# Start-up order of the first pair's stores and loads, placement of the fourth pair's first gathers, and order of the first activations

A Trainium2 kernel in raw Bass, reviewed for correctness before it was run.

## The reference

~~~python
import numpy as np
import jax
import jax.numpy as jnp
def _softmax(x, axis=-1):
    return jax.nn.softmax(x, axis=axis)
def _gelu(x):
    return jax.nn.gelu(x, approximate=True)
def _silu(x):
    return jax.nn.silu(x)
def _sigmoid(x):
    return jax.nn.sigmoid(x)
def _layernorm(x, axis=-1, eps=1e-05):
    m = jnp.mean(x, axis=axis, keepdims=True)
    v = jnp.var(x, axis=axis, keepdims=True)
    return (x - m) / jnp.sqrt(v + eps)
def _scatter_add(tgt, idx, src, axis=0):
    return tgt.at[idx].add(src)
def _segment_sum(src, seg, n):
    return jax.ops.segment_sum(src, seg, n)
kernel_name = 'mk_dlrm_tower_d1_rec_r8_ea4f64'
def setup_inputs(seed: int=0):
    np.random.seed(seed)
    _w = jnp.asarray
    def _rec_inputs():
        import jax
        import jax.numpy as jnp
        _tk = jax.random.key(seed)
        dense_ctx = jax.random.normal(jax.random.fold_in(_tk, 190), (1024, 16), jnp.float32)
        ids = jnp.stack([jax.random.randint(jax.random.fold_in(_tk, 200 + f), (1024,), 0, v, jnp.int32) for f, v in enumerate([1000, 12500, 125000, 12500, 125000, 1250, 1000, 1000, 1250, 125000, 1000, 12500, 125000, 125000, 1000, 1250, 125000, 12500, 125000, 12500, 1000, 12500, 125000, 125000, 125000, 1000, 125000, 1000, 1250, 1000, 125000, 12500])], axis=1)
        tbl_0 = 0.05 * jax.random.normal(jax.random.fold_in(_tk, 500 + 0), (1000, 16), jnp.float32)
        tbl_1 = 0.05 * jax.random.normal(jax.random.fold_in(_tk, 500 + 1), (12500, 16), jnp.float32)
        tbl_2 = 0.05 * jax.random.normal(jax.random.fold_in(_tk, 500 + 2), (125000, 16), jnp.float32)
        tbl_3 = 0.05 * jax.random.normal(jax.random.fold_in(_tk, 500 + 3), (12500, 16), jnp.float32)
        tbl_4 = 0.05 * jax.random.normal(jax.random.fold_in(_tk, 500 + 4), (125000, 16), jnp.float32)
        tbl_5 = 0.05 * jax.random.normal(jax.random.fold_in(_tk, 500 + 5), (1250, 16), jnp.float32)
        tbl_6 = 0.05 * jax.random.normal(jax.random.fold_in(_tk, 500 + 6), (1000, 16), jnp.float32)
        tbl_7 = 0.05 * jax.random.normal(jax.random.fold_in(_tk, 500 + 7), (1000, 16), jnp.float32)
        tbl_8 = 0.05 * jax.random.normal(jax.random.fold_in(_tk, 500 + 8), (1250, 16), jnp.float32)
        tbl_9 = 0.05 * jax.random.normal(jax.random.fold_in(_tk, 500 + 9), (125000, 16), jnp.float32)
        tbl_10 = 0.05 * jax.random.normal(jax.random.fold_in(_tk, 500 + 10), (1000, 16), jnp.float32)
        tbl_11 = 0.05 * jax.random.normal(jax.random.fold_in(_tk, 500 + 11), (12500, 16), jnp.float32)
        tbl_12 = 0.05 * jax.random.normal(jax.random.fold_in(_tk, 500 + 12), (125000, 16), jnp.float32)
        tbl_13 = 0.05 * jax.random.normal(jax.random.fold_in(_tk, 500 + 13), (125000, 16), jnp.float32)
        tbl_14 = 0.05 * jax.random.normal(jax.random.fold_in(_tk, 500 + 14), (1000, 16), jnp.float32)
        tbl_15 = 0.05 * jax.random.normal(jax.random.fold_in(_tk, 500 + 15), (1250, 16), jnp.float32)
        tbl_16 = 0.05 * jax.random.normal(jax.random.fold_in(_tk, 500 + 16), (125000, 16), jnp.float32)
        tbl_17 = 0.05 * jax.random.normal(jax.random.fold_in(_tk, 500 + 17), (12500, 16), jnp.float32)
        tbl_18 = 0.05 * jax.random.normal(jax.random.fold_in(_tk, 500 + 18), (125000, 16), jnp.float32)
        tbl_19 = 0.05 * jax.random.normal(jax.random.fold_in(_tk, 500 + 19), (12500, 16), jnp.float32)
        tbl_20 = 0.05 * jax.random.normal(jax.random.fold_in(_tk, 500 + 20), (1000, 16), jnp.float32)
        tbl_21 = 0.05 * jax.random.normal(jax.random.fold_in(_tk, 500 + 21), (12500, 16), jnp.float32)
        tbl_22 = 0.05 * jax.random.normal(jax.random.fold_in(_tk, 500 + 22), (125000, 16), jnp.float32)
        tbl_23 = 0.05 * jax.random.normal(jax.random.fold_in(_tk, 500 + 23), (125000, 16), jnp.float32)
        tbl_24 = 0.05 * jax.random.normal(jax.random.fold_in(_tk, 500 + 24), (125000, 16), jnp.float32)
        tbl_25 = 0.05 * jax.random.normal(jax.random.fold_in(_tk, 500 + 25), (1000, 16), jnp.float32)
        tbl_26 = 0.05 * jax.random.normal(jax.random.fold_in(_tk, 500 + 26), (125000, 16), jnp.float32)
        tbl_27 = 0.05 * jax.random.normal(jax.random.fold_in(_tk, 500 + 27), (1000, 16), jnp.float32)
        tbl_28 = 0.05 * jax.random.normal(jax.random.fold_in(_tk, 500 + 28), (1250, 16), jnp.float32)
        tbl_29 = 0.05 * jax.random.normal(jax.random.fold_in(_tk, 500 + 29), (1000, 16), jnp.float32)
        tbl_30 = 0.05 * jax.random.normal(jax.random.fold_in(_tk, 500 + 30), (125000, 16), jnp.float32)
        tbl_31 = 0.05 * jax.random.normal(jax.random.fold_in(_tk, 500 + 31), (12500, 16), jnp.float32)
        _rk = jax.random.fold_in(_tk, 7)
        W_top1 = 0.0693375 * jax.random.normal(jax.random.fold_in(_tk, 801), (208, 512), jnp.float32)
        W_top2 = 0.0441942 * jax.random.normal(jax.random.fold_in(_tk, 802), (512, 256), jnp.float32)
        W_top3 = 0.0625 * jax.random.normal(jax.random.fold_in(_tk, 803), (256, 1), jnp.float32)
        b_top1 = jnp.zeros((512,), jnp.float32)
        b_top2 = jnp.zeros((256,), jnp.float32)
        return (dense_ctx, ids, tbl_0, tbl_1, tbl_2, tbl_3, tbl_4, tbl_5, tbl_6, tbl_7, tbl_8, tbl_9, tbl_10, tbl_11, tbl_12, tbl_13, tbl_14, tbl_15, tbl_16, tbl_17, tbl_18, tbl_19, tbl_20, tbl_21, tbl_22, tbl_23, tbl_24, tbl_25, tbl_26, tbl_27, tbl_28, tbl_29, tbl_30, tbl_31, W_top1, b_top1, W_top2, b_top2, W_top3)
    dense_ctx, ids, tbl_0, tbl_1, tbl_2, tbl_3, tbl_4, tbl_5, tbl_6, tbl_7, tbl_8, tbl_9, tbl_10, tbl_11, tbl_12, tbl_13, tbl_14, tbl_15, tbl_16, tbl_17, tbl_18, tbl_19, tbl_20, tbl_21, tbl_22, tbl_23, tbl_24, tbl_25, tbl_26, tbl_27, tbl_28, tbl_29, tbl_30, tbl_31, W_top1, b_top1, W_top2, b_top2, W_top3 = _rec_inputs()
    def _L0_rec_setup():
        import jax, jax.numpy as jnp
        import numpy as np
        B, M, D = (2048, 32, 16)
        LAYERS = [64, 64, 64]
        key = jax.random.key(seed)
        ks = jax.random.split(key, 4)
        inp = {'embeddings': jax.random.normal(ks[0], (B, M, D), dtype=jnp.float32)}
        hk_1 = M
        for i, hk in enumerate(LAYERS):
            scale = (2.0 / (M * hk_1 + hk)) ** 0.5
            inp[f'W{i}'] = jax.random.normal(ks[i + 1], (M, hk_1, hk), dtype=jnp.float32) * scale
            hk_1 = hk
        return inp
    _L0_rec_all = _L0_rec_setup()
    _L0_rec_in = {k: v for k, v in _L0_rec_all.items() if k in ('W0', 'W1', 'W2')}
    del _L0_rec_all
    return {'dense_ctx': dense_ctx, 'ids': ids, 'tbl_0': tbl_0, 'tbl_1': tbl_1, 'tbl_2': tbl_2, 'tbl_3': tbl_3, 'tbl_4': tbl_4, 'tbl_5': tbl_5, 'tbl_6': tbl_6, 'tbl_7': tbl_7, 'tbl_8': tbl_8, 'tbl_9': tbl_9, 'tbl_10': tbl_10, 'tbl_11': tbl_11, 'tbl_12': tbl_12, 'tbl_13': tbl_13, 'tbl_14': tbl_14, 'tbl_15': tbl_15, 'tbl_16': tbl_16, 'tbl_17': tbl_17, 'tbl_18': tbl_18, 'tbl_19': tbl_19, 'tbl_20': tbl_20, 'tbl_21': tbl_21, 'tbl_22': tbl_22, 'tbl_23': tbl_23, 'tbl_24': tbl_24, 'tbl_25': tbl_25, 'tbl_26': tbl_26, 'tbl_27': tbl_27, 'tbl_28': tbl_28, 'tbl_29': tbl_29, 'tbl_30': tbl_30, 'tbl_31': tbl_31, 'W_top1': W_top1, 'b_top1': b_top1, 'W_top2': W_top2, 'b_top2': b_top2, 'W_top3': W_top3, 'L0_rec_W0': _L0_rec_in['W0'], 'L0_rec_W1': _L0_rec_in['W1'], 'L0_rec_W2': _L0_rec_in['W2']}
def reference(dense_ctx, ids, tbl_0, tbl_1, tbl_2, tbl_3, tbl_4, tbl_5, tbl_6, tbl_7, tbl_8, tbl_9, tbl_10, tbl_11, tbl_12, tbl_13, tbl_14, tbl_15, tbl_16, tbl_17, tbl_18, tbl_19, tbl_20, tbl_21, tbl_22, tbl_23, tbl_24, tbl_25, tbl_26, tbl_27, tbl_28, tbl_29, tbl_30, tbl_31, W_top1, b_top1, W_top2, b_top2, W_top3, L0_rec_W0, L0_rec_W1, L0_rec_W2):
    import jax
    import jax.numpy as jnp
    def _L0_rec_ref(embeddings, W0, W1, W2):
        import jax, jax.numpy as jnp
        import numpy as np
        B, M, D = (2048, 32, 16)
        LAYERS = [64, 64, 64]
        x0 = embeddings
        xk = x0
        outs = []
        for W in (W0, W1, W2):
            xk = jax.nn.relu(jnp.einsum('bmd,bhd,mhk->bkd', x0, xk, W))
            outs.append(jnp.sum(xk, axis=2))
        return jnp.concatenate(outs, axis=1)
    e = jnp.stack([tbl_0[ids[:, 0]], tbl_1[ids[:, 1]], tbl_2[ids[:, 2]], tbl_3[ids[:, 3]], tbl_4[ids[:, 4]], tbl_5[ids[:, 5]], tbl_6[ids[:, 6]], tbl_7[ids[:, 7]], tbl_8[ids[:, 8]], tbl_9[ids[:, 9]], tbl_10[ids[:, 10]], tbl_11[ids[:, 11]], tbl_12[ids[:, 12]], tbl_13[ids[:, 13]], tbl_14[ids[:, 14]], tbl_15[ids[:, 15]], tbl_16[ids[:, 16]], tbl_17[ids[:, 17]], tbl_18[ids[:, 18]], tbl_19[ids[:, 19]], tbl_20[ids[:, 20]], tbl_21[ids[:, 21]], tbl_22[ids[:, 22]], tbl_23[ids[:, 23]], tbl_24[ids[:, 24]], tbl_25[ids[:, 25]], tbl_26[ids[:, 26]], tbl_27[ids[:, 27]], tbl_28[ids[:, 28]], tbl_29[ids[:, 29]], tbl_30[ids[:, 30]], tbl_31[ids[:, 31]]], axis=1)
    z = _L0_rec_ref(e, L0_rec_W0, L0_rec_W1, L0_rec_W2)
    z = z.reshape(z.shape[0], -1)
    h = jnp.concatenate([z, dense_ctx], axis=1)
    h = jnp.maximum(h @ W_top1 + b_top1, 0.0)
    h = jnp.maximum(h @ W_top2 + b_top2, 0.0)
    y = h @ W_top3
    return y
_drawn_inputs = setup_inputs
def setup_inputs(seed=0):
    import zlib
    import numpy as np
    out = dict(_drawn_inputs(seed))
    spreads = {'b_top1': (0.0, 2.0), 'b_top2': (0.0, 0.8)}
    factors = {'tbl_0': 8.0,
     'tbl_1': 8.0,
     'tbl_2': 8.0,
     'tbl_3': 8.0,
     'tbl_4': 8.0,
     'tbl_5': 8.0,
     'tbl_6': 8.0,
     'tbl_7': 8.0,
     'tbl_8': 8.0,
     'tbl_9': 8.0,
     'tbl_10': 8.0,
     'tbl_11': 8.0,
     'tbl_12': 8.0,
     'tbl_13': 8.0,
     'tbl_14': 8.0,
     'tbl_15': 8.0,
     'tbl_16': 8.0,
     'tbl_17': 8.0,
     'tbl_18': 8.0,
     'tbl_19': 8.0,
     'tbl_20': 8.0,
     'tbl_21': 8.0,
     'tbl_22': 8.0,
     'tbl_23': 8.0,
     'tbl_24': 8.0,
     'tbl_25': 8.0,
     'tbl_26': 8.0,
     'tbl_27': 8.0,
     'tbl_28': 8.0,
     'tbl_29': 8.0,
     'tbl_30': 8.0,
     'tbl_31': 8.0,
     'L0_rec_W0': 3.639,
     'L0_rec_W1': 8.0,
     'L0_rec_W2': 8.0,
     'dense_ctx': 7.584}
    for name, (base, spread) in spreads.items():
        noise = np.random.default_rng([zlib.crc32(name.encode()), seed]).standard_normal(out[name].shape)
        drawn = base * np.exp(spread * noise) if base else spread * noise
        out[name] = jnp.asarray(drawn.astype(out[name].dtype))
    for name, factor in factors.items():
        out[name] = (out[name] * factor).astype(out[name].dtype)
    return out
~~~

## The kernel before

This version passed the check below.

~~~python
from contextlib import ExitStack
import concourse.bass as bass
from concourse import mybir
F32 = mybir.dt.float32
I32 = mybir.dt.int32
U32 = mybir.dt.uint32
ALU = mybir.AluOpType
RELU = mybir.ActivationFunctionType.Relu
AX_X = mybir.AxisListType.X
B, M, D = 1024, 32, 16
K = 64
Q = 4
CHUNK = 512
PAIR = 2 * CHUNK
HC = CHUNK // 2
NP = B * D // PAIR
BC = CHUNK // D
GPP = 2 * BC // Q
HG = GPP // 2
LEAD = 4
T = M // Q
DVE_UNITS = 6
POOL_UNITS = 2
RING = 4
M_BUFS = 3
EDGE = 128
L0_UNITS = 2
PER_ITER = 2 * DVE_UNITS + L0_UNITS
F1, F2 = 512, 256
NCTX = 16
def build(nc, ids, limits, tables, wa, wb, w1, w2, wt1, bt1, wt2, bt2, wt3, dense, out):
    ctx = ExitStack()
    with ctx:
        def sb(name, shape, dt=F32):
            return ctx.enter_context(nc.sbuf_tensor(name, shape, dt))
        def pb(name, shape):
            return ctx.enter_context(nc.psum_tensor(name, shape, F32))
        def sem(name):
            return ctx.enter_context(nc.semaphore(name))
        x0_dram = nc.dram_tensor("x0_scratch", [NP, 2 * M, PAIR], F32).ap()
        ids_sb = sb("ids_sb", [128, NP * GPP], I32)
        lim_sb = sb("lim_sb", [128, 2])
        rows_sb = sb("rows_sb", [128, NP * GPP], U32)
        row_now = [sb(f"row_now{i}", [128, GPP], U32) for i in range(2)]
        gath = [sb(f"gath{i}", [128, GPP, D]) for i in range(2)]
        x_rep = sb("x_rep", [128, PAIR])
        x_rot = sb("x_rot", [128, 4, PAIR])
        x16 = sb("x16", [2 * M, 2, CHUNK])
        m_rep = sb("m_rep", [128, M_BUFS * T, PAIR])
        wa_sb = sb("wa_sb", [128, 5, K])
        wb_sb = sb("wb_sb", [128, 4, K])
        w0_sb = sb("w0_sb", [128, 4, K])
        w_sb = [None, sb("w1_sb", [128, 2, T, K]), sb("w2_sb", [128, 2, T, K])]
        b1_sb = sb("b1_sb", [128, F1 // 128])
        b2_sb = sb("b2_sb", [128, F2 // 128])
        wt3_sb = sb("wt3_sb", [128, F2 // 128])
        state = [sb(f"state{l}", [128, CHUNK]) for l in range(3)]
        z_sb = [sb(f"z{l}_sb", [128, NP, BC]) for l in range(3)]
        xb_pool = [sb(f"xb_pool{l}", [128, PAIR]) for l in range(2)]
        prod = sb("prod", [128, RING, 2, PAIR])
        prod16 = sb("prod16", [2 * M, CHUNK])
        prod_pool = sb("prod_pool", [128, POOL_UNITS, 2, PAIR])
        z01 = x_rot[:, 0, :]
        z2c = x_rot[0:K + NCTX, 1, :]
        wt2_sb = x_rot[:, 2, :].rearrange("p (c f) -> p c f", f=F2)
        wt1a = x_rot[:, 3, 0:F1]
        wt1b = x_rot[0:K + NCTX, 3, F1:2 * F1]
        h1 = prod[:, 0:2, :, :].rearrange("p a b c -> p (a b) c")
        h2 = prod[:, 2, :, :]
        y_sb = prod[0:1, 3, 0, :]
        rep = [pb(f"rep{v}", [128, PAIR]) for v in range(2)]
        acc = [[pb("acc0", [128, CHUNK])] * 2, [pb(f"acc1_{i}", [128, CHUNK]) for i in range(2)],
               [pb("acc2", [128, CHUNK])] * 2]
        acc_first = [acc[0][0], acc[2][0]]
        top = [rep[0][:, 0:CHUNK], rep[0][:, CHUNK:PAIR], rep[1][:, 0:CHUNK], rep[1][:, CHUNK:PAIR]]
        ids_in = sem("ids_in")
        w0_in = sem("w0_in")
        w1_in = sem("w1_in")
        w2_in = sem("w2_in")
        top_in = sem("top_in")
        rows_ready = sem("rows_ready")
        w0_summed = sem("w0_summed")
        w0_ready = sem("w0_ready")
        rows_staged = sem("rows_staged")
        gathered = [sem(f"gathered{i}") for i in range(2)]
        x0_stored = sem("x0_stored")
        x_first = sem("x_first")
        gathered_first = sem("gathered_first")
        stored_first = sem("stored_first")
        p16_first = sem("p16_first")
        layer0_first = sem("layer0_first")
        rep_first = sem("rep_first")
        xb_first = sem("xb_first")
        m_first = sem("m_first")
        x_in = sem("x_in")
        m_in = [sem(f"m_in{i}") for i in range(2)]
        unit_ready = sem("unit_ready")
        unit_used = sem("unit_used")
        p16_ready = sem("p16_ready")
        p16_used = sem("p16_used")
        pool_ready = sem("pool_ready")
        pool_used = sem("pool_used")
        edge_ready = sem("edge_ready")
        rep_ready = sem("rep_ready")
        state_ready = [sem(f"state_ready{l}") for l in range(3)]
        z_ready = [sem(f"z_ready{l}") for l in range(3)]
        xb_ready = [sem(f"xb_ready{l}") for l in range(2)]
        sp_passed = sem("sp_passed")
        pool_passed = sem("pool_passed")
        z_in = [sem(f"z_in{i}") for i in range(2)]
        top_ready = sem("top_ready")
        top_read = sem("top_read")
        h2_ready = sem("h2_ready")
        y_done = sem("y_done")
        y_ready = sem("y_ready")
        out_done = sem("out_done")
        def after(eng, s, count):
            if isinstance(count, int) and count <= 0:
                return
            eng.wait_ge(s, count)
        def apart(eng, mark, s, count):
            eng.wait_ge(s, count)
            if not isinstance(count, int):
                eng.sem_inc(mark, 1)
        def units_before(p):
            if isinstance(p, int) and p == 0:
                return L0_UNITS
            return PER_ITER * p + L0_UNITS - DVE_UNITS - (L0_UNITS if isinstance(p, int) and p == NP else 0)
        def layer2_at(p):
            if isinstance(p, int) and p == NP:
                return 0
            return L0_AT if isinstance(p, int) and p == NP - 1 else L2_AT
        def slot_of(p, par, n):
            if isinstance(p, int):
                return (units_before(p) + n) % RING
            return (PER_ITER * par + L0_UNITS - DVE_UNITS + n) % RING
        def pool_before(p):
            return 0 if isinstance(p, int) and p == 0 else 2 * POOL_UNITS * p - POOL_UNITS
        L0_AT, L2_AT = DVE_UNITS, DVE_UNITS + L0_UNITS
        FIRST = [(0, 0, 0, 0), (1, 0, 0, 0), (1, 0, 0, 4), (0, 1, 0, 0), (1, 0, 1, 0), (1, 1, 0, 0), (1, 1, 0, 4),
                 (1, 1, 1, 0)]
        FIRST_HALF1 = 3
        ORDER0 = T // 2
        assert 2 * PER_ITER % RING == 0
        def reps_before(p):
            return 4 * p - 2 - (2 if isinstance(p, int) and p == NP else 0)
        def edges_before(p):
            return 2 * p - 2
        def m_tiles(p, t, n, lo=0, hi=PAIR):
            first = p % M_BUFS * T + t
            return m_rep[:, first:first + n, lo:hi] if isinstance(p, int) else m_rep[:, bass.ds(first, n), lo:hi]
        def halves(tiles):
            return tiles.rearrange("p t (s c) -> p (t s) c", c=CHUNK)
        def chunk_of(p, ap, a):
            if isinstance(p, int) and p == 0:
                return ap.rearrange("p (h a c) -> p a h c", h=2, a=2)[:, a]
            return ap[:, CHUNK * a:CHUNK * a + CHUNK]
        def in_chunk(p, ap):
            return ap.rearrange("p (h c) -> p h c", h=2) if isinstance(p, int) and p == 0 else ap
        def pairs(eng, body, first, last):
            for p in range(first):
                body(p, p % 2, p // 2)
            with eng.Fori(first // 2, last // 2) as s:
                for par in range(2):
                    body(2 * s + par, par, s)
            for p in range(last, NP + 1):
                body(p, p % 2, p // 2)
        block = ctx.enter_context(nc.Block())
        @block.sync
        def _(sp):
            sp.dma_start(ids_sb[:, :], ids).then_inc(ids_in, 16)
            sp.dma_start(lim_sb[:, :], limits).then_inc(ids_in, 16)
            sp.dma_start(wa_sb[:, :, :], wa).then_inc(w0_in, 16)
            sp.dma_start(wb_sb[:, :, :], wb).then_inc(w0_in, 16)
            sp.dma_start(w_sb[1][:, :, :, :], w1).then_inc(w1_in, 16)
            sp.dma_start(w_sb[2][:, :, :, :], w2).then_inc(w2_in, 16)
            def store_x0(p, par, s):
                apart(sp, sp_passed, gathered[par], 16 * GPP * (s + 1) - (0 if par else 16 * HG))
                for q in range(Q):
                    dst = x0_dram[p, :, PAIR // Q * q:PAIR // Q * (q + 1)].rearrange("(again m) c -> m again c", again=2)
                    src = gath[par][M * q:M * q + M, :, :].rearrange("m g d -> m (g d)")
                    sp.dma_start(dst, src[:, None, :].to_broadcast([M, 2, PAIR // Q])).then_inc(x0_stored, 16)
                apart(sp, sp_passed, x0_stored, 64 * (p + 1))
            def load_x(p):
                for q in range(Q):
                    sp.dma_start(x_rep[M * q:M * q + M, :], x0_dram[p, 0:M, :]).then_inc(x_in, 16)
                    rows = x0_dram[p, q:q + 1, :]
                    src = bass.AP(rows.tensor, rows.offset, [[PAIR, M], [Q * PAIR, T // 2], [1, PAIR]])
                    sp.dma_start(x_rot[M * q:M * q + M, :, :], src).then_inc(x_in, 16)
                for a in range(2):
                    rows = x0_dram[p, 0:1, CHUNK * a:CHUNK * a + CHUNK]
                    src = bass.AP(rows.tensor, rows.offset, [[PAIR, M], [M // 2 * PAIR, 2], [1, CHUNK]])
                    sp.dma_start(x16[M * a:M * a + M, :, :], src).then_inc(x_in, 16)
            def load_m(p, par):
                for q in range(Q):
                    first = p % M_BUFS * T
                    dst = m_rep[M * q:M * q + M, first:first + T, :] if isinstance(p, int) else \
                        m_rep[M * q:M * q + M, bass.ds(first, T), :]
                    rows = x0_dram[p, q:q + 1, :]
                    src = bass.AP(rows.tensor, rows.offset, [[0, M], [Q * PAIR, T], [1, PAIR]])
                    sp.dma_start(dst, src).then_inc(m_in[par], 16)
            for h, stored, x_sem, m_sem in ((0, stored_first, x_first, m_first), (1, x0_stored, x_in, m_in[0])):
                cols = slice(CHUNK * h, CHUNK * h + CHUNK)
                sp.wait_ge(gathered[0] if h else gathered_first, 16 * HG)
                for q in range(Q):
                    run = CHUNK // Q
                    dst = x0_dram[0, :, CHUNK * h + run * q:CHUNK * h + run * q + run]
                    src = gath[0][M * q:M * q + M, HG * h:HG * h + HG, :].rearrange("m g d -> m (g d)")
                    sp.dma_start(dst.rearrange("(again m) c -> m again c", again=2),
                                 src[:, None, :].to_broadcast([M, 2, run])).then_inc(stored, 16)
                sp.wait_ge(stored, 64)
                for q in range(Q):
                    sp.dma_start(x_rep[M * q:M * q + M, cols], x0_dram[0, 0:M, cols]).then_inc(x_sem, 16)
                    rows = x0_dram[0, q:q + 1, cols]
                    src = bass.AP(rows.tensor, rows.offset, [[PAIR, M], [Q * PAIR, T // 2], [1, CHUNK]])
                    sp.dma_start(x_rot[M * q:M * q + M, :, cols], src).then_inc(x_sem, 16)
                for a in range(2):
                    rows = x0_dram[0, 0:1, CHUNK * h + HC * a:CHUNK * h + HC * a + HC]
                    src = bass.AP(rows.tensor, rows.offset, [[PAIR, M], [M // 2 * PAIR, 2], [1, HC]])
                    sp.dma_start(x16[M * a:M * a + M, :, HC * h:HC * h + HC], src).then_inc(x_sem, 16)
                for q in range(Q):
                    rows = x0_dram[0, q:q + 1, cols]
                    src = bass.AP(rows.tensor, rows.offset, [[0, M], [Q * PAIR, T], [1, CHUNK]])
                    sp.dma_start(m_rep[M * q:M * q + M, 0:T, cols], src).then_inc(m_sem, 16)
            store_x0(1, 1, 0)
            sp.wait_ge(unit_ready, FIRST_HALF1 + 1)
            sp.wait_ge(p16_ready, 1)
            load_x(1)
            def body(p, par, s):
                peeled = isinstance(p, int)
                if not peeled or p + 1 < NP:
                    if not peeled or p > 1:
                        apart(sp, sp_passed, unit_ready, units_before(p))
                        apart(sp, sp_passed, pool_ready, pool_before(p))
                    load_m(p + 1, 1 - par)
                if not peeled or p + 2 < NP:
                    store_x0(p + 2, par, s + 1)
                    apart(sp, sp_passed, unit_ready, units_before(p) + L2_AT)
                    apart(sp, sp_passed, p16_ready, p + 2)
                    load_x(p + 2)
            pairs(sp, body, 2, NP - 2)
            sp.wait_ge(unit_ready, units_before(NP - 2) + L2_AT)
            sp.wait_ge(p16_ready, NP)
            for src, dst in ((wt1[0:2 * K, :], wt1a), (wt1[2 * K:3 * K + NCTX, :], wt1b), (wt2, wt2_sb), (wt3, wt3_sb[:, :]),
                             (bt1, b1_sb[:, :]), (bt2, b2_sb[:, :]), (dense, z2c[K:K + NCTX, :])):
                sp.dma_start(dst, src).then_inc(top_in, 16)
            for half in range(2):
                ps = slice(NP // 2 * half, NP // 2 * half + NP // 2)
                for l, dst in ((0, z01[0:K, :]), (1, z01[K:2 * K, :]), (2, z2c[0:K, :])):
                    sp.wait_ge(z_ready[l], ps.stop)
                    v = dst.rearrange("k (p a b) -> k p a b", a=2, b=BC)
                    for a in range(2):
                        sp.dma_start(v[:, ps, a, :], z_sb[l][K * a:K * a + K, ps, :]).then_inc(z_in[half], 16)
            sp.wait_ge(y_ready, Q)
            sp.dma_start(out.rearrange("b one -> one b"), y_sb).then_inc(out_done, 16)
            sp.wait_ge(out_done, 16)
        @block.gpsimd
        def _(pool):
            pool.wait_ge(rows_ready, 1)
            def stage(p, par):
                if isinstance(p, int):
                    src = rows_sb[:, GPP * p:GPP * p + GPP]
                else:
                    src = rows_sb[:, bass.ds(p * GPP, GPP)]
                nc.gpsimd.tensor_copy(row_now[par][:, :], src).then_inc(rows_staged, 1)
                apart(pool, pool_passed, rows_staged, p + 1)
            def gather(par, first, count, signal=None):
                for g in range(first, first + count):
                    pool.indirect_dma_start(
                        out=gath[par][:, g, :], out_offset=None, in_=tables,
                        in_offset=bass.IndirectOffsetOnAxis(ap=row_now[par][:, g:g + 1], axis=0),
                    ).then_inc(signal or gathered[par], 16)
            stage(0, 0)
            gather(0, 0, HG, gathered_first)
            gather(0, HG, HG)
            stage(1, 1)
            gather(1, 0, GPP)
            def first_product(h):
                pool.wait_ge(m_in[0] if h else m_first, 64)
                pool.wait_ge(xb_first, h + 1)
                cols = slice(CHUNK * h, CHUNK * h + CHUNK)
                nc.gpsimd.tensor_tensor(
                    halves(prod_pool[:, h]), m_rep[:, T // 2:T, cols],
                    xb_pool[0][:, None, cols].to_broadcast([128, T // 2, CHUNK]), ALU.mult,
                ).then_inc(pool_ready, 1)
            first_product(0)
            pool.wait_ge(x0_stored, 64)
            stage(2, 0)
            gather(0, 0, HG // 2)
            first_product(1)
            gather(0, HG // 2, GPP - HG // 2)
            pool.wait_ge(x0_stored, 128)
            stage(3, 1)
            gather(1, 0, LEAD)
            def products(l, p, number):
                apart(pool, pool_passed, xb_ready[l - 1], p if l == 1 else p + 1)
                for u in range(POOL_UNITS):
                    if not isinstance(number, int) or number + u - POOL_UNITS + 1 > 0:
                        apart(pool, pool_passed, pool_used, number + u - POOL_UNITS + 1)
                    hi = PAIR - EDGE if u == POOL_UNITS - 1 else PAIR
                    nc.gpsimd.tensor_tensor(
                        prod_pool[:, u, :, 0:hi], m_tiles(p, T - 2 * POOL_UNITS + 2 * u, 2, 0, hi),
                        xb_pool[l - 1][:, None, 0:hi].to_broadcast([128, 2, hi]), ALU.mult,
                    ).then_inc(pool_ready, 1)
            def body(p, par, s):
                peeled = isinstance(p, int)
                if peeled and p == 0:
                    return
                if not peeled or p < NP:
                    apart(pool, pool_passed, m_in[par], 64 * (s + 1))
                    products(1, p, pool_before(p))
                if not peeled or p + 2 < NP:
                    gather(par, LEAD, HG)
                products(2, p - 1, pool_before(p) + (POOL_UNITS if not peeled or p < NP else 0))
                if not peeled or p + 2 < NP:
                    gather(par, LEAD + HG, GPP - HG - LEAD)
                if not peeled or p + 3 < NP:
                    pool.wait_ge(x0_stored, 64 * (p + 2))
                    stage(p + 3, 1 - par)
                    gather(1 - par, 0, LEAD)
            pairs(pool, body, 2, NP - 4)
        @block.vector
        def _(dve):
            dve.wait_ge(ids_in, 32)
            nc.vector.tensor_scalar(rows_sb[:, :], ids_sb[:, :], lim_sb[:, 0:1], lim_sb[:, 1:2],
                                    ALU.min, ALU.add).then_inc(rows_ready, 1)
            dve.wait_ge(w0_in, 32)
            nc.vector.tensor_tensor(w0_sb[:, :, :], wa_sb[:, 0:4, :], wb_sb[:, :, :], ALU.add).then_inc(w0_summed, 1)
            dve.wait_ge(w0_summed, 1)
            nc.vector.tensor_copy(w0_sb[0:M, 0, :], wa_sb[0:M, 0, :]).then_inc(w0_ready, 1)
            def unit(number, slot, in0, in1):
                after(dve, unit_used, number - RING + 1)
                nc.vector.tensor_tensor(prod[:, slot, :, :], in0, in1[:, None, :].to_broadcast([128, 2, PAIR]),
                                        ALU.mult).then_inc(unit_ready, 1)
            def layer0(p, number, slot):
                dve.wait_ge(x_in, 160 * (p + 1))
                for u in range(L0_UNITS):
                    unit(number + u, (slot + u) % RING, x_rot[:, 2 * u:2 * u + 2, :], x_rep)
                after(dve, p16_used, p)
                nc.vector.tensor_tensor(prod16[:, :], x16[:, 0, :], x16[:, 1, :], ALU.mult).then_inc(p16_ready, 1)
            def sum_d(l, p):
                dve.wait_ge(state_ready[l], p + 1)
                if isinstance(p, int):
                    dst = z_sb[l][:, p, :]
                else:
                    dst = z_sb[l][:, bass.ds(p, 1), :].rearrange("k o b -> k (o b)")
                nc.vector.tensor_reduce(out=dst, in_=state[l][:, :].rearrange("k (b d) -> k b d", d=D),
                                        op=ALU.add, axis=AX_X).then_inc(z_ready[l], 1)
            def edge(p, pool_number):
                after(dve, pool_used, pool_number)
                lo = PAIR - EDGE
                nc.vector.tensor_tensor(prod_pool[:, POOL_UNITS - 1, :, lo:PAIR], m_tiles(p, T - 2, 2, lo, PAIR),
                                        rep[1][:, None, lo:PAIR].to_broadcast([128, 2, EDGE]),
                                        ALU.mult).then_inc(edge_ready, 1)
            def layer(l, p, number, slot, reps, sums, pool_number):
                dve.wait_ge(rep_ready, reps)
                for u in range(DVE_UNITS):
                    if u == ORDER0:
                        dve.wait_ge(rep_ready, reps + 1)
                    v, t = divmod(2 * u, T)
                    unit(number + u, (slot + u) % RING, m_tiles(p, t, 2), rep[v])
                    if u == ORDER0:
                        edge(p, pool_number)
                    if u in sums:
                        sum_d(*sums[u])
            for n, (l, h, v, t) in enumerate(FIRST):
                cols = slice(CHUNK * h, CHUNK * h + CHUNK)
                if l == 0:
                    dve.wait_ge(x_in if h else x_first, 160)
                    in0, in1 = x_rot[:, :, cols], x_rep[:, cols]
                else:
                    dve.wait_ge(m_in[0] if h else m_first, 64)
                    dve.wait_ge(rep_first, 2 * h + v + 1)
                    in0, in1 = m_rep[:, t:t + T // 2, cols], rep[v][:, cols]
                after(dve, unit_used, n - RING + 1)
                nc.vector.tensor_tensor(halves(prod[:, n % RING]), in0,
                                        in1[:, None, :].to_broadcast([128, T // 2, CHUNK]),
                                        ALU.mult).then_inc(unit_ready, 1)
                if l == 0:
                    half = slice(HC * h, HC * h + HC)
                    nc.vector.tensor_tensor(prod16[:, half], x16[:, 0, half], x16[:, 1, half],
                                            ALU.mult).then_inc(p16_ready if h else p16_first, 1)
            sum_d(0, 0)
            def body(p, par, s):
                peeled = isinstance(p, int)
                before = units_before(p)
                if peeled and p == 0:
                    pass
                elif not peeled or p < NP:
                    dve.wait_ge(m_in[par], 64 * (s + 1))
                    sums = {2: (0, p)}
                    if not peeled or p > 1:
                        sums[3] = (2, p - 2)
                    layer(1, p, before, slot_of(p, par, 0), reps_before(p) - 1, sums, pool_before(p))
                if not peeled or p + 1 < NP:
                    layer0(p + 1, before + L0_AT, slot_of(p, par, L0_AT))
                if not peeled or p > 0:
                    at = layer2_at(p)
                    sums = {1: (1, p - 1)}
                    if peeled and p == NP:
                        sums[4] = (2, p - 2)
                    layer(2, p - 1, before + at, slot_of(p, par, at), reps_before(p) + 1, sums,
                          pool_before(p) + (POOL_UNITS if not peeled or p < NP else 0))
            pairs(dve, body, 2, NP - 2)
            sum_d(2, NP - 1)
            dve.wait_ge(top_ready, 2 * (F1 + F2) // 128 + 1)
            for j in range(2, Q):
                nc.vector.tensor_copy(y_sb[:, B // Q * j:B // Q * j + B // Q],
                                      top[0][M * j:M * j + 1, 0:B // Q]).then_inc(y_ready, 1)
        @block.scalar
        def _(act):
            def relu_state(l, p, par):
                after(act, z_ready[l], p)
                nc.scalar.activation(state[l][:, :], acc[l][par][:, :], RELU).then_inc(state_ready[l], 1)
            def order0(l, p, par):
                for a in range(2):
                    for c in range(2):
                        last = nc.scalar.activation(chunk_of(p, rep[0][K * c:K * c + K, :], a),
                                                    in_chunk(p, acc[l][par][K * a:K * a + K, :]), RELU)
                last.then_inc(rep_ready, 1)
            def order1(l, p, par, dst):
                for a in range(2):
                    for q in range(Q):
                        h = K * a + M * ((q + 1) % 2)
                        last = nc.scalar.activation(chunk_of(p, dst[M * q:M * q + M, :], a),
                                                    in_chunk(p, acc[l][par][h:h + M, :]), RELU)
                return last
            for h in range(2):
                act.wait_ge(p16_used if h else layer0_first, 1)
                src = slice(HC * h, HC * h + HC)
                for v, dst, signal in ((0, rep[0], rep_first), (1, rep[1], rep_first), (1, xb_pool[0], xb_first)):
                    for a in range(2):
                        cols = slice(CHUNK * h + HC * a, CHUNK * h + HC * a + HC)
                        rows = K if v == 0 else M
                        for c in range(128 // rows):
                            k = K * a + (0 if v == 0 else M * ((c + 1) % 2))
                            last = nc.scalar.activation(dst[rows * c:rows * c + rows, cols],
                                                        acc_first[h][k:k + rows, src], RELU)
                    last.then_inc(signal, 1)
            for h in range(2):
                last = nc.scalar.activation(state[0][:, HC * h:HC * h + HC], acc_first[h][:, HC * h:HC * h + HC], RELU)
            last.then_inc(state_ready[0], 1)
            def body(p, par, s):
                peeled = isinstance(p, int)
                before = units_before(p)
                if not peeled or p > 0:
                    act.wait_ge(unit_used, (units_before(p - 1) if peeled else before - PER_ITER) + DVE_UNITS)
                    if not peeled or p > 1:
                        act.wait_ge(pool_ready, pool_before(p))
                    order1(1, p - 1, 1 - par, xb_pool[1]).then_inc(xb_ready[1], 1)
                    made = before - DVE_UNITS if peeled and p == NP else before
                    act.wait_ge(unit_ready, made + ORDER0)
                    order0(1, p - 1, 1 - par)
                    act.wait_ge(edge_ready, edges_before(p) + (0 if peeled and p == NP else 1))
                    act.wait_ge(unit_ready, made + DVE_UNITS)
                    order1(1, p - 1, 1 - par, rep[1]).then_inc(rep_ready, 1)
                    relu_state(1, p - 1, 1 - par)
                if not peeled or p + 1 < NP:
                    act.wait_ge(p16_used, p + 2)
                    if peeled and p == 0:
                        act.wait_ge(unit_ready, before + DVE_UNITS)
                        order0(0, p + 1, par)
                        act.wait_ge(pool_ready, POOL_UNITS)
                        order1(0, p + 1, par, xb_pool[0]).then_inc(xb_ready[0], 1)
                    else:
                        act.wait_ge(pool_ready, pool_before(p) + POOL_UNITS)
                        order1(0, p + 1, par, xb_pool[0]).then_inc(xb_ready[0], 1)
                        act.wait_ge(unit_ready, before + L2_AT + ORDER0)
                        order0(0, p + 1, par)
                        act.wait_ge(edge_ready, edges_before(p) + 2)
                        act.wait_ge(unit_ready, before + L2_AT + DVE_UNITS)
                    order1(0, p + 1, par, rep[1]).then_inc(rep_ready, 1)
                    relu_state(0, p + 1, par)
                if peeled and p == NP:
                    act.wait_ge(unit_used, before)
                    relu_state(2, p - 2, 1 - par)
                if not peeled or 0 < p != NP - 1:
                    act.wait_ge(unit_used, before + layer2_at(p) + DVE_UNITS)
                    relu_state(2, p - 1, par)
            pairs(act, body, 2, NP - 2)
            act.wait_ge(top_in, 7 * 16)
            g = 0
            for half in range(2):
                for mt in range(F1 // 128):
                    act.wait_ge(top_ready, g + 1)
                    nc.scalar.activation(h1[:, mt, CHUNK * half:CHUNK * half + CHUNK], top[g % 4], RELU,
                                         bias=b1_sb[:, mt:mt + 1]).then_inc(top_read, 1)
                    g += 1
            for half in range(2):
                for mt in range(F2 // 128):
                    act.wait_ge(top_ready, g + 1)
                    nc.scalar.activation(h2[:, mt, CHUNK * half:CHUNK * half + CHUNK], top[g % 4], RELU,
                                         bias=b2_sb[:, mt:mt + 1]).then_inc(top_read, 1)
                    g += 1
            act.wait_ge(top_ready, g + 1)
            for j in range(2):
                nc.scalar.copy(y_sb[:, B // Q * j:B // Q * j + B // Q],
                               top[0][M * j:M * j + 1, 0:B // Q]).then_inc(y_ready, 1)
        @block.tensor
        def _(pe):
            def add_tiles(p, bank, tiles, ws, start, stop):
                for i, w in enumerate(ws):
                    for a in range(2):
                        last = nc.tensor.matmul(bank[K * a:K * a + K, :], w,
                                                chunk_of(p, tiles[i], a),
                                                start=start and i == 0, stop=stop and i == len(ws) - 1)
                return last
            def layer0(p, number, slot):
                for u in range(L0_UNITS):
                    pe.wait_ge(unit_ready, number + u + 1)
                    add_tiles(p, acc[0][0], [prod[:, (slot + u) % RING, i, :] for i in range(2)],
                              [w0_sb[:, 2 * u + i, :] for i in range(2)], u == 0, False).then_inc(unit_used, 1)
                pe.wait_ge(p16_ready, p + 1)
                for a in range(2):
                    last = nc.tensor.matmul(acc[0][0][K * a:K * a + K, :], wa_sb[M * a:M * a + M, 4, :],
                                            prod16[M * a:M * a + M, :], start=False, stop=True)
                last.then_inc(p16_used, 1)
            def layer(l, p, bank, number, slot, pool_number, edges):
                order = [0, 1, 2, 3, "p0", 4, "p1", 5]
                for k, u in enumerate(order):
                    first, final = k == 0, k == len(order) - 1
                    if isinstance(u, str):
                        u = int(u[1:])
                        if u == POOL_UNITS - 1:
                            pe.wait_ge(edge_ready, edges)
                        pe.wait_ge(pool_ready, pool_number + u + 1)
                        t = T - 2 * POOL_UNITS + 2 * u
                        add_tiles(p, bank, [prod_pool[:, u, i, :] for i in range(2)],
                                  [w_sb[l][:, 1, t + i, :] for i in range(2)], first, final).then_inc(pool_used, 1)
                    else:
                        v, t = divmod(2 * u, T)
                        pe.wait_ge(unit_ready, number + u + 1)
                        add_tiles(p, bank, [prod[:, (slot + u) % RING, i, :] for i in range(2)],
                                  [w_sb[l][:, v, t + i, :] for i in range(2)], first, final).then_inc(unit_used, 1)
            pe.wait_ge(w0_ready, 1)
            pe.wait_ge(w1_in, 16)
            pe.wait_ge(w2_in, 16)
            def add_half(bank, h, tiles, ws, start, stop):
                for i, w in enumerate(ws):
                    for a in range(2):
                        last = nc.tensor.matmul(bank[K * a:K * a + K, HC * h:HC * h + HC], w,
                                                tiles[:, i, HC * a:HC * a + HC],
                                                start=start and i == 0, stop=stop and i == len(ws) - 1)
                return last
            def first_pool(h, stop):
                pe.wait_ge(pool_ready, h + 1)
                add_half(acc[1][0], h, halves(prod_pool[:, h]), [w_sb[1][:, 1, T // 2 + i, :] for i in range(T // 2)],
                         False, stop).then_inc(pool_used, 1)
            for n, (l, h, v, t) in enumerate(FIRST):
                if n == len(FIRST) - 1:
                    first_pool(1, False)
                pe.wait_ge(unit_ready, n + 1)
                ws = [(w_sb[l][:, v, t + i, :] if l else w0_sb[:, i, :]) for i in range(T // 2)]
                add_half(acc[1][0] if l else acc_first[h], h, halves(prod[:, n % RING]), ws, (v, t) == (0, 0),
                         n == len(FIRST) - 1).then_inc(unit_used, 1)
                if l == 0:
                    pe.wait_ge(p16_ready if h else p16_first, 1)
                    for a in range(2):
                        last = nc.tensor.matmul(acc_first[h][K * a:K * a + K, HC * h:HC * h + HC],
                                                wa_sb[M * a:M * a + M, 4, :],
                                                prod16[M * a:M * a + M, HC * h:HC * h + HC], start=False, stop=True)
                    last.then_inc(p16_used if h else layer0_first, 1)
                elif (h, v) == (0, 1):
                    first_pool(0, True)
            def body(p, par, s):
                peeled = isinstance(p, int)
                before = units_before(p)
                if not peeled or 0 < p < NP:
                    after(pe, state_ready[1], p - 1)
                    layer(1, p, acc[1][par], before, slot_of(p, par, 0), pool_before(p), edges_before(p) + 1)
                if not peeled or p + 1 < NP:
                    pe.wait_ge(state_ready[0], p + 1)
                    layer0(p + 1, before + L0_AT, slot_of(p, par, L0_AT))
                if not peeled or p > 0:
                    after(pe, state_ready[2], p - 1)
                    at = layer2_at(p)
                    layer(2, p - 1, acc[2][0], before + at, slot_of(p, par, at),
                          pool_before(p) + (POOL_UNITS if not peeled or p < NP else 0),
                          edges_before(p) + (2 if not peeled or p < NP else 1))
            pairs(pe, body, 2, NP - 2)
            pe.wait_ge(top_in, 7 * 16)
            g = 0
            for half in range(2):
                pe.wait_ge(z_in[half], 6 * 16)
                cols = slice(CHUNK * half, CHUNK * half + CHUNK)
                for mt in range(F1 // 128):
                    f = slice(128 * mt, 128 * mt + 128)
                    after(pe, top_read, g - 3)
                    nc.tensor.matmul(top[g % 4], wt1a[:, f], z01[:, cols], start=True, stop=False)
                    nc.tensor.matmul(top[g % 4], wt1b[:, f], z2c[:, cols], start=False, stop=True).then_inc(top_ready, 1)
                    g += 1
            for half in range(2):
                cols = slice(CHUNK * half, CHUNK * half + CHUNK)
                for mt in range(F2 // 128):
                    pe.wait_ge(top_read, max(g - 3, (half + 1) * (F1 // 128)))
                    for kt in range(F1 // 128):
                        last = nc.tensor.matmul(top[g % 4], wt2_sb[:, kt, 128 * mt:128 * mt + 128], h1[:, kt, cols],
                                                start=kt == 0, stop=kt == F1 // 128 - 1)
                    last.then_inc(top_ready, 1)
                    g += 1
            pe.wait_ge(top_read, g)
            for kt in range(F2 // 128):
                for j in range(Q):
                    last = nc.tensor.matmul(top[0][M * j:M * j + 1, 0:B // Q], wt3_sb[:, kt:kt + 1],
                                            h2[:, kt, B // Q * j:B // Q * j + B // Q],
                                            start=kt == 0, stop=kt == F2 // 128 - 1)
            last.then_inc(top_ready, 1)
def kernel(**inputs):
    import numpy as np
    import concourse.bacc as bacc
    from concourse.bass_utils import run_bass_kernel_spmd
    nc = bacc.Bacc("TRN2", target_bir_lowering=False, num_devices=1)
    tbls = [np.asarray(inputs[f"tbl_{f}"]) for f in range(M)]
    sizes = np.array([t.shape[0] for t in tbls])
    firsts = np.concatenate([[0], np.cumsum(sizes)[:-1]])
    h = np.arange(M)
    rot = (h[None, :] + np.arange(17)[:, None]) % M
    w0 = np.asarray(inputs["L0_rec_W0"])
    first_term = w0[h[None, :], rot]
    second_term = w0[rot[:16], h[None, :]]
    def quadrants(a):
        return a.reshape(-1, Q, M, K).transpose(1, 2, 0, 3).reshape(Q * M, -1, K)
    wa = np.zeros((Q * M, 5, K), np.float32)
    wa[:, 0:4] = quadrants(first_term[:16])
    wa[0:2 * M, 4] = np.tile(first_term[16], (2, 1))
    def by_tile(w):
        w = np.asarray(w).reshape(T, Q, 2, M, K).transpose(1, 3, 2, 0, 4)
        return np.stack([w[q][:, [q % 2, 1 - q % 2]] for q in range(Q)]).reshape(128, 2, T, K)
    def by_column(v, n):
        return np.asarray(v).reshape(n, 128).T
    ids = np.asarray(inputs["ids"])
    first = ids[:2 * BC].reshape(2, 2, 2, HG, M)
    rest = ids.reshape(NP, Q, GPP, M)[1:]
    ids = np.concatenate([first.transpose(0, 2, 4, 1, 3).reshape(128, 1, GPP),
                          rest.transpose(1, 3, 0, 2).reshape(128, NP - 1, GPP)], 1).reshape(128, -1)
    args = {
        "ids": ids,
        "limits": np.tile(np.stack([sizes - 1, firsts], 1).astype(np.float32), (Q, 1)),
        "tables": np.concatenate(tbls, axis=0),
        "wa": wa,
        "wb": quadrants(second_term),
        "w1": by_tile(inputs["L0_rec_W1"]),
        "w2": by_tile(inputs["L0_rec_W2"]),
        "wt1": np.asarray(inputs["W_top1"]),
        "bt1": by_column(inputs["b_top1"], F1 // 128),
        "wt2": np.asarray(inputs["W_top2"]).reshape(F1 // 128, 128, F2).transpose(1, 0, 2),
        "bt2": by_column(inputs["b_top2"], F2 // 128),
        "wt3": by_column(inputs["W_top3"], F2 // 128),
        "dense": np.asarray(inputs["dense_ctx"]).T,
    }
    arrays, aps = {}, []
    for name, a in args.items():
        a = np.ascontiguousarray(a)
        arrays[f"in_{name}"] = a
        aps.append(nc.dram_tensor(f"in_{name}", a.shape, mybir.dt.from_np(a.dtype), kind="ExternalInput").ap())
    aps.append(nc.dram_tensor("out_y", (B, 1), F32, kind="ExternalOutput").ap())
    build(nc, *aps)
    r = run_bass_kernel_spmd(nc, [arrays], core_ids=[0])
    return r.results[0]["out_y"]
~~~

## The change

The change shortens the start of the pipeline. On the sync queue, the second half of pair 0 is stored to scratch before the large replicated load of the first half is issued, so the wait for that store overlaps useful transfers. On GpSimd, staging and the leading gathers for pair 3 move behind the layer-1 products of pair 1, so those products are not held up. On ScalarE, the copy of the first activation that GpSimd needs is written before the second rotated copy in PSUM, so the first GpSimd product can begin sooner.

~~~diff
--- before.py
+++ after.py
@@ -198,18 +198,21 @@
                         m_rep[M * q:M * q + M, bass.ds(first, T), :]
                     rows = x0_dram[p, q:q + 1, :]
                     src = bass.AP(rows.tensor, rows.offset, [[0, M], [Q * PAIR, T], [1, PAIR]])
                     sp.dma_start(dst, src).then_inc(m_in[par], 16)
-            for h, stored, x_sem, m_sem in ((0, stored_first, x_first, m_first), (1, x0_stored, x_in, m_in[0])):
-                cols = slice(CHUNK * h, CHUNK * h + CHUNK)
+            stored_half = [stored_first, x0_stored]
+            def store_half(h):
                 sp.wait_ge(gathered[0] if h else gathered_first, 16 * HG)
                 for q in range(Q):
                     run = CHUNK // Q
                     dst = x0_dram[0, :, CHUNK * h + run * q:CHUNK * h + run * q + run]
                     src = gath[0][M * q:M * q + M, HG * h:HG * h + HG, :].rearrange("m g d -> m (g d)")
                     sp.dma_start(dst.rearrange("(again m) c -> m again c", again=2),
-                                 src[:, None, :].to_broadcast([M, 2, run])).then_inc(stored, 16)
-                sp.wait_ge(stored, 64)
+                                 src[:, None, :].to_broadcast([M, 2, run])).then_inc(stored_half[h], 16)
+            def load_x_half(h):
+                x_sem = x_in if h else x_first
+                cols = slice(CHUNK * h, CHUNK * h + CHUNK)
+                sp.wait_ge(stored_half[h], 64)
                 for q in range(Q):
                     sp.dma_start(x_rep[M * q:M * q + M, cols], x0_dram[0, 0:M, cols]).then_inc(x_sem, 16)
                     rows = x0_dram[0, q:q + 1, cols]
                     src = bass.AP(rows.tensor, rows.offset, [[PAIR, M], [Q * PAIR, T // 2], [1, CHUNK]])
@@ -217,12 +220,20 @@
                 for a in range(2):
                     rows = x0_dram[0, 0:1, CHUNK * h + HC * a:CHUNK * h + HC * a + HC]
                     src = bass.AP(rows.tensor, rows.offset, [[PAIR, M], [M // 2 * PAIR, 2], [1, HC]])
                     sp.dma_start(x16[M * a:M * a + M, :, HC * h:HC * h + HC], src).then_inc(x_sem, 16)
+            def load_m_half(h):
+                cols = slice(CHUNK * h, CHUNK * h + CHUNK)
                 for q in range(Q):
                     rows = x0_dram[0, q:q + 1, cols]
                     src = bass.AP(rows.tensor, rows.offset, [[0, M], [Q * PAIR, T], [1, CHUNK]])
-                    sp.dma_start(m_rep[M * q:M * q + M, 0:T, cols], src).then_inc(m_sem, 16)
+                    sp.dma_start(m_rep[M * q:M * q + M, 0:T, cols], src).then_inc(m_in[0] if h else m_first, 16)
+            store_half(0)
+            load_x_half(0)
+            store_half(1)
+            load_m_half(0)
+            load_x_half(1)
+            load_m_half(1)
             store_x0(1, 1, 0)
             sp.wait_ge(unit_ready, FIRST_HALF1 + 1)
             sp.wait_ge(p16_ready, 1)
             load_x(1)
@@ -288,11 +299,8 @@
             stage(2, 0)
             gather(0, 0, HG // 2)
             first_product(1)
             gather(0, HG // 2, GPP - HG // 2)
-            pool.wait_ge(x0_stored, 128)
-            stage(3, 1)
-            gather(1, 0, LEAD)
             def products(l, p, number):
                 apart(pool, pool_passed, xb_ready[l - 1], p if l == 1 else p + 1)
                 for u in range(POOL_UNITS):
                     if not isinstance(number, int) or number + u - POOL_UNITS + 1 > 0:
@@ -308,8 +316,12 @@
                     return
                 if not peeled or p < NP:
                     apart(pool, pool_passed, m_in[par], 64 * (s + 1))
                     products(1, p, pool_before(p))
+                if peeled and p == 1:
+                    pool.wait_ge(x0_stored, 128)
+                    stage(3, 1)
+                    gather(1, 0, LEAD)
                 if not peeled or p + 2 < NP:
                     gather(par, LEAD, HG)
                 products(2, p - 1, pool_before(p) + (POOL_UNITS if not peeled or p < NP else 0))
                 if not peeled or p + 2 < NP:
@@ -427,9 +439,9 @@
                 return last
             for h in range(2):
                 act.wait_ge(p16_used if h else layer0_first, 1)
                 src = slice(HC * h, HC * h + HC)
-                for v, dst, signal in ((0, rep[0], rep_first), (1, rep[1], rep_first), (1, xb_pool[0], xb_first)):
+                for v, dst, signal in ((0, rep[0], rep_first), (1, xb_pool[0], xb_first), (1, rep[1], rep_first)):
                     for a in range(2):
                         cols = slice(CHUNK * h + HC * a, CHUNK * h + HC * a + HC)
                         rows = K if v == 0 else M
                         for c in range(128 // rows):
~~~

## The check

The check is the build for the chip, then a run in the instruction-level simulator with its race detector on. The run must end, and the outputs must be finite and agree with the reference within bounds. The ways it can end:

A. it passes
B. a data race: two accesses to the same memory (SBUF, PSUM or DRAM) that nothing orders, a PSUM bank conflict among them
C. a semaphore race: a wait that different increments can meet, or an increment or clear that is not ordered with a wait and can change what the wait sees
D. deadlock or hang: instructions wait on each other for ever, whether the build finds the cycle, the simulator stops, or the run times out
E. NaN or inf turns up in an output or on the way
F. wrong values: finite, but they differ from the reference by more than the check allows
G. a read of memory that was never written or still holds another tile's data, or an access out of bounds
H. the build refuses the kernel: no space, an operand or instruction that the hardware rules do not allow, or a check of the builder such as low-precision accumulation
I. the chip stops the program with an error

## The review, before the run

**Scratch stores and loads of pair 0 (sync).** The order is now store 0, x-load 0, store 1, m-load 0, x-load 1, m-load 1.
- `load_m_half(0)` has no wait of its own. It follows `load_x_half(0)` on the same queue, whose `sp.wait_ge(stored_half[h], 64)` covers all four stores (4 × 16).
- `load_m_half(1)` is covered the same way by `x0_stored` ≥ 64 in `load_x_half(1)`.
- `store_half(1)` writes columns 512 to 1023 while half-0 loads read columns 0 to 511. Those were already concurrent before, and the bytes are disjoint.

**Reuse of `gath[0]` and `row_now[0]`.** GpSimd waits only for `x0_stored` ≥ 64 before `stage(2, 0)` and the pair 2 gathers. It relies on half 0 being stored as well. `load_x_half(0)` still stands before `store_half(1)`, so sync has seen `stored_first` ≥ 64 before any half-1 store is issued, and the implication survives. Issuing both stores first would have broken it. Both halves' gathers were also awaited, so their index reads have ended.

**Counts at start-up.** `x_first` and `x_in` each get 10 × 16 = 160 per half, matching the DVE wait. `m_first` and `m_in[0]` each get 64. `gathered[0]` reaches 128 from half 1, then 384 after pair 2, matching 256·2 − 128. Sync waits for `x0_stored` ≥ 64 before `store_x0(1)` can add to it, and for 128 before `store_x0(2)`. No partial count can therefore be met by a later store.

**Pair 3 gathers (least trusted place).** `pool.wait_ge(x0_stored, 128)`, `stage(3, 1)` and `gather(1, 0, LEAD)` now sit in body 1.
- 128 means pair 1's stores landed, which required `gathered[1]` ≥ 256. `gath[1]` and `row_now[1]` are both free.
- Stage numbers stay in order: 3 completes at `rows_staged` 3, 4 at 4, and pair 4 at the end of the same body at 5.
- The gathers number 4 + 8 + 4 = 16, so `gathered[1]` reaches 512, as `store_x0(3, 1, 1)` needs.
- `x0_stored` may already be 192 at this wait, as was possible before. It cannot reach 256, because `store_x0(3)` needs these gathers.
- The guard `peeled and p == 1` runs exactly once. Body 1 is emitted before the loop, and body 0 returns early.

**Deadlock.** Products of pair 1 now precede these gathers.
- They need `m_in[1]` 64 from `load_m(1)`, which sync issues in body 0 before it needs pair 3.
- They need `xb_ready[0]` 1, made after two first products and layer 0 of pair 1, and `pool_used` 1 and 2 from the first-pair matmuls.
- `store_x0(2)` needs only pair 2's gathers, issued before body 1. `load_x(2)` needs `unit_ready` 10 and `p16_ready` 2, from DVE's body 0.
- Sync then blocks on pair 3. The last four gathers already followed `products(2, 0)`, and nothing in that product's chain needs pair 3.
- Delaying `load_m_half(0)` behind `gathered[0]` ≥ 128 is safe. GpSimd issues those gathers before `first_product(0)` waits for `m_first`.

**First activations.** Swapping `xb_pool[0]` and `rep[1]` leaves `rep_first` at 1, 2, 3, 4 for (h, v), exactly the DVE's `2 * h + v + 1`. `xb_first` still reaches h + 1 after its own group's last instruction. No consumer infers one from the other: GpSimd reads only `xb_pool`, DVE only `rep`.

**PSUM.** By the Trainium skill's "PSUM — Partial Sum Buffer", engines must keep apart per bank and quadrant. Each 512-column half of `rep[v]` is one 2 KiB bank. ACT writes `rep[1]` half 0 while DVE reads `rep[0]` half 0, a different bank. DVE waits for `rep_first` 2 before touching the former. The reads of `acc_first[h]` and later overwrites keep `state_ready[0]`.

**Rewrites after start-up.** ACT's body 0 rewrites `rep` after `unit_ready` 8 and `xb_pool[0]` after `pool_ready` 2, unchanged. `load_x(1)` still waits for `FIRST_HALF1 + 1` units and `p16_ready`.

**Shapes, names, numerics.** The slices are moved verbatim, and `cols`, `x_sem` and `stored_half` are defined where used. No tile or semaphore is added, and the arithmetic and matmul accumulation order are unchanged.

Chances: A 95%, B 1.5%, C 1%, D 1%, E 0.2%, F 0.5%, G 0.3%, H 0.4%, I 0.1%.

Forecast: A

## The result

The version passed the check.

## Why

The pass covers the build, the race detector and the comparison with the reference. The reasons below are read from the code, and the slips named are not run.

**Scratch order on sync.** `load_m_half(0)` has no wait of its own. It is called after `load_x_half(0)`, which has already executed `sp.wait_ge(stored_half[h], 64)`. That is four stores at 16 each, so columns 0 to 511 of pair 0 have landed in `x0_dram`. `store_half(1)` writes columns 512 to 1023, which are disjoint bytes. Calling `load_m_half(0)` ahead of `load_x_half(0)` would have left it reading scratch that nothing ordered after the store.

**Reuse of `gath[0]` and `row_now[0]`.** Two lines together free them for pair 2.
- `first_product(0)` waits for `m_first` ≥ 64. The m-load of half 0 is issued only after sync has seen `stored_first` ≥ 64, so half 0 of `gath[0]` has been read.
- `pool.wait_ge(x0_stored, 64)` covers half 1. `store_x0(1, 1, 0)` cannot supply those increments early, because `load_x_half(1)` waits for 64 first.
- Each half's store follows its own gather wait, so the index reads from `row_now[0]` have ended too.

**Pair 3's gathers in body 1.** The block stands before `gather(par, LEAD, HG)`, and that order matters.
- `pool.wait_ge(x0_stored, 128)` shows that pair 1's stores have read `gath[1]`. Those stores had waited for `gathered[1]` ≥ 256.
- `stage(3, 1)` then replaces the row numbers and waits for `rows_staged` ≥ 4. Pair 4's stage follows at 5.
- The gathers come to 4 + 8 + 4 = 16, so `gathered[1]` reaches 512, the count `store_x0(3, 1, 1)` asks for.

Placed after `gather(par, LEAD, HG)`, the block would have let eight gathers use pair 1's row numbers. `gath[1]` itself would already be free there, because `products(1, 1)` follows a wait on `m_in[1]` ≥ 64, and sync issues that load only after its own wait for `x0_stored` ≥ 128. Without the guard `peeled and p == 1` the block would repeat and break the counts.

**Progress.** In code order, `load_m(1, 1)` stands in sync's body 0, ahead of `store_x0(3, 1, 1)` in body 1. On GpSimd, `products(1, 1)` now stands ahead of the pair 3 gathers.
- The products wait for `m_in[1]`, whose load sync issues before it asks for anything of pair 3.
- They also wait for `xb_ready[0]` ≥ 1. ACT gives that after `p16_used` 2, `unit_ready` 8 and `pool_ready` 2, all of which come from pairs 0 and 1.
- Sync's wait for `gathered[1]` ≥ 512 already depended on gathers placed after `products(2, 0)`, so the move adds no cycle.

**First activations.** `rep_first` still counts `rep[0]`, `rep[1]` for half 0 and then half 1, which is what `2 * h + v + 1` expects. `xb_first` is raised after its own group, and of these three copies GpSimd reads only `xb_pool[0]`.
- Each half of `rep[v]` is 512 fp32 columns, one bank.
- DVE waits for a bank's own count before reading it.

The evidence gives no timing, so it does not show whether the start became shorter.

## On a chip

No chip run is shown, so any gain in time is open. The swapped activations signal only on the last instruction of each group, which is sound if ScalarE also completes its instructions in order; the Trainium skill's "TensorE: Matmul & The Clock Gate" states that ACT's queue is strict FIFO, which does not by itself say in what order its writes land.

## The review in hindsight

The forecast was right. What decided it was counting each moved wait against its producers and checking that body 1's products need nothing of pair 3.

One step was wrong. The review says "GpSimd waits only for `x0_stored` ≥ 64 before `stage(2, 0)` and the pair 2 gathers", and of the implication it draws from that count: "Issuing both stores first would have broken it." It took `pool.wait_ge(x0_stored, 64)` as GpSimd's only evidence that half 0 had been stored. But `first_product(0)` stands before that wait and contains `pool.wait_ge(m_in[0] if h else m_first, 64)`. The m-load behind `m_first` follows sync's wait on `stored_first`, so half 0 would be covered in that order too. The conclusion about the actual code does not change. With both stores issued first, the reuse would still be ordered through `m_first`.

A second line is misnumbered if its numbers are read as pairs: "3 completes at `rows_staged` 3, 4 at 4". With `apart(pool, pool_passed, rows_staged, p + 1)`, pair 2 completes at 3, pair 3 at 4 and pair 4 at 5.

The place it trusted least, the pair 3 gathers, was a fair choice, because their position among the other gathers matters.

## What to carry to other kernels

When DMAs are reordered on one queue, find for each load the wait that shows its source has landed, since the Trainium skill's "DMA: Bandwidth & Descriptors" says that queue order alone does not. When a refill moves later, check that it still precedes every use of the refreshed indices, recount its semaphore, and check that nothing now placed before it waits on it. Before calling an order fragile, follow every earlier wait on the same engine, because one of them may already imply the missing fact.
